# A change to a kernel

A Trainium2 kernel in raw Bass. Each change is traced through the code before it is run; then its result is given, and at the end why.

## The inputs

From the reference program:

~~~python
kernel_name = 'mk_perceiver_d2_seqx_r4_2e2080'
~~~

The reference program's inputs, by name, type and shape:

~~~text
x: float32 [1, 256, 512]
ctx_2048: float32 [1, 4096, 512]
L0_xattn_Wq: float32 [512, 512]
L0_xattn_Wk: float32 [512, 512]
L0_xattn_Wv: float32 [512, 512]
L0_attn_Wq: float32 [512, 512]
L0_attn_bq: float32 [512]
L0_attn_Bq: float32 [16, 512]
L0_attn_Aq: float32 [512, 16]
L0_attn_Wk: float32 [512, 512]
L0_attn_bk: float32 [512]
L0_attn_Bk: float32 [16, 512]
L0_attn_Ak: float32 [512, 16]
L0_attn_Wv: float32 [512, 512]
L0_attn_bv: float32 [512]
L0_attn_Bv: float32 [16, 512]
L0_attn_Av: float32 [512, 16]
L0_attn_Wo: float32 [512, 512]
L0_attn_bo: float32 [512]
L0_attn_Bo: float32 [16, 512]
L0_attn_Ao: float32 [512, 16]
L0_ffn_gate_w: float32 [16, 512]
L0_ffn_w_gate: float32 [16, 512, 352]
L0_ffn_w_up: float32 [16, 512, 352]
L0_ffn_w_down: float32 [16, 352, 512]
L0_ffn_ws_gate: float32 [512, 704]
L0_ffn_ws_up: float32 [512, 704]
L0_ffn_ws_down: float32 [704, 512]
L1_xattn_wq: float32 [512, 512]
L1_xattn_bq: float32 [512]
L1_xattn_wkv: float32 [1024, 512]
L1_xattn_bkv: float32 [1024]
L1_xattn_wp: float32 [512, 512]
L1_xattn_bp: float32 [512]
L1_attn_wq: float32 [512, 512]
L1_attn_wk: float32 [512, 128]
L1_attn_wv: float32 [512, 128]
L1_attn_wo: float32 [512, 512]
L1_ffn_wg: float32 [32, 512]
L1_ffn_w1: float32 [32, 512, 192]
L1_ffn_v1: float32 [32, 512, 192]
L1_ffn_w2: float32 [32, 192, 512]
~~~

## The kernel

This version passes the check below. Parts that the changes do not touch are left out, as marked.

~~~python
from contextlib import ExitStack
import concourse.bass as bass
import numpy as np
from concourse import mybir
F32 = mybir.dt.float32
F32R = mybir.dt.float32r
F16 = mybir.dt.float16
BF16 = mybir.dt.bfloat16
I32 = mybir.dt.int32
ALU = mybir.AluOpType
ACT = mybir.ActivationFunctionType
AX = mybir.AxisListType.X
P = 128
D = 512
NC = D // P
L = 256
NT = L // P
M = 4096
MT = M // P
LN_EPS = 1e-5
ROUND = 12582912.0
class Shared:
    pass
def stage_setup(nc, ctx, A):
    g = Shared()
    g.x = ctx.enter_context(nc.sbuf_tensor("x_res", [P, NT, D], F32))
    g.xn = ctx.enter_context(nc.sbuf_tensor("x_norm", [P, NT, D], F32))
    g.xnT = ctx.enter_context(nc.sbuf_tensor("x_norm_T", [P, NC, L], F32))
    g.ident = ctx.enter_context(nc.sbuf_tensor("ident", [P, P], F32))
    g.ident16 = ctx.enter_context(nc.sbuf_tensor("ident16", [P, P], F16))
    g.ones = ctx.enter_context(nc.sbuf_tensor("ones", [P, P], F32))
    g.zeros = ctx.enter_context(nc.sbuf_tensor("zeros", [P, 512], BF16))
    g.neg_half = ctx.enter_context(nc.sbuf_tensor("neg_half", [P, 64], F32))
    g.bank = [ctx.enter_context(nc.psum_tensor(f"bank{i}", [P, 512], F32)) for i in range(8)]
    g.norms = 0
    g.step, g.var_ready, g.rstd_ready, g.normed, g.turned = (
        ctx.enter_context(nc.semaphore("norm_" + n)) for n in ("step", "var_ready", "rstd_ready", "normed", "turned"))
    loaded = ctx.enter_context(nc.semaphore("x_loaded"))
    cleared = ctx.enter_context(nc.semaphore("ident_cleared"))
    made = ctx.enter_context(nc.semaphore("ident_made"))
    with nc.semaphore("first_of_stages") as first:
        g.stage_semaphores = range(first.num, 256)
    with nc.Block() as block:
        @block.sync
        def _(sp):
            sp.dma_start(g.x[:, :, :], A["x"]).then_inc(loaded, 16)
            sp.wait_ge(loaded, 16)
        @block.gpsimd
        def _(pool):
            pool.memset(g.ident[:, :], 0.0).then_inc(cleared, 1)
            pool.memset(g.ones[:, :], 1.0)
            pool.memset(g.neg_half[:, :], -0.5)
            pool.memset(g.zeros[:, :], 0.0)
            pool.wait_ge(cleared, 1)
            pool.affine_select(out=g.ident[:, :], in_=g.ident[:, :], compare_op=ALU.not_equal, fill=1.0,
                               base=0, pattern=[[-1, P]], channel_multiplier=1).then_inc(made, 1)
            pool.wait_ge(made, 1)
            pool.tensor_copy(g.ident16[:, :], g.ident[:, :])
    return g
def stage_layernorm(nc, g, tag, prefetch):
    with ExitStack() as ctx:
        stats = ctx.enter_context(nc.sbuf_tensor(tag + "stats", [P, NT, 6], F32))
        mv = ctx.enter_context(nc.sbuf_tensor(tag + "mean_var", [P, NT, 2], F32))
        veps = ctx.enter_context(nc.sbuf_tensor(tag + "var_eps", [P, NT], F32))
        rstd = ctx.enter_context(nc.sbuf_tensor(tag + "rstd", [P, NT], F32))
        i = g.norms
        g.norms += 1
        with nc.Block() as block:
            @block.sync
            def _(sp):
                if i:
                    sp.sem_clear(g.stage_semaphores)
                prefetch(sp)
            @block.vector
            def _(dve):
                for t in range(NT):
                    dve.bn_stats(stats[:, t, :], g.x[:, t, :]).then_inc(g.step, 1)
# ... lines 78 to 102 left out
            def _(act):
                act.wait_ge(g.turned, 2 * i + 2)
                act.activation(g.xnT[:, 2:4, :].rearrange("p c n -> p (c n)"), g.bank[1][:, :], ACT.Copy)
def stage_finish(nc, ctx, g, out):
    stored = ctx.enter_context(nc.semaphore("out_stored"))
# ... lines 108 to 112 left out
XH = 32
XHD = D // XH
XP = XH // 2
XG = XH // 4
RMS_EPS = 1e-6
class WeightSplit:
    def __init__(self, nc, ctx, tag, src, raw, hi, lo):
        self.src, self.raw, self.hi, self.lo = src, raw, hi, lo
        self.loaded = [ctx.enter_context(nc.semaphore(f"{tag}loaded{c}")) for c in range(NC)]
        self.rounded = ctx.enter_context(nc.semaphore(tag + "rounded"))
    def load(self, sp):
        for c in range(NC):
            sp.dma_start(self.raw[:, c, :], self.src[:, c, :]).then_inc(self.loaded[c], 16)
    def round(self, act, c):
        act.wait_ge(self.loaded[c], 16)
        act.activation(self.hi[:, c, :], self.raw[:, c, :], ACT.Copy).then_inc(self.rounded, 1)
    def rest(self, eng, c):
        eng.wait_ge(self.rounded, c + 1)
        return eng.tensor_tensor(self.lo[:, c, :], self.raw[:, c, :], self.hi[:, c, :].bitcast(F32), ALU.subtract)
def product3(pe, out, a, b, start, stop):
    pe.matmul(out, a[0], b[0], start=start, stop=False, skip_group_check=True)
    pe.matmul(out, a[1], b[0], start=False, stop=False, skip_group_check=True)
    return pe.matmul(out, a[0], b[1], start=False, stop=stop, skip_group_check=True)
RSQRT_STEPS = 10
def rsqrt(dve, y, x, t, done, count):
    dve.tensor_scalar(y.bitcast(I32), x.bitcast(I32), -0.5, 1597463007.0, ALU.mult, ALU.add).then_inc(done, 1)
    for i in range(3):
        dve.wait_ge(done, count + 3 * i + 1)
        dve.tensor_tensor(t, y, y, ALU.mult).then_inc(done, 1)
        dve.wait_ge(done, count + 3 * i + 2)
        dve.scalar_tensor_tensor(out=t, in0=t, scalar=-0.5, in1=x, op0=ALU.mult, op1=ALU.mult).then_inc(done, 1)
        dve.wait_ge(done, count + 3 * i + 3)
        dve.scalar_tensor_tensor(out=y, in0=t, scalar=1.5, in1=y, op0=ALU.add, op1=ALU.mult).then_inc(done, 1)
    dve.wait_ge(done, count + RSQRT_STEPS)
def heads_of(a, d):
    return a.rearrange("p (h d) -> p h d", d=d)
def stage_cross0(nc, g, A):
    with ExitStack() as ctx:
        def sb(name, shape, dt):
            return ctx.enter_context(nc.sbuf_tensor("x0_" + name, shape, dt))
        def sem(name):
            return ctx.enter_context(nc.semaphore("x0_" + name))
        q_pad = sb("q_pad", [P, XP, 2 * L], F16)
        w_hi = sb("w_hi", [P, NC, 2 * D], F32R)
        w_lo = sb("w_lo", [P, NC, 2 * D], F32R)
        ctx_raw = sb("ctx_raw", [P, 2, NC * P], F32)
        ctx_loaded = [sem("ctx_loaded0"), sem("ctx_loaded1")]
        wq = sb("wq", [P, NC, D], F32)
        q_sq = sb("q_sq", [P, NT, D], F32)
        q_ss = sb("q_ss", [P, NT, XH], F32)
        q_rs = sb("q_rs", [P, NT, XH], F32)
        q_tmp = sb("q_tmp", [P, XH], F32)
        qn = sb("qn", [P, NT, D], F32)
        q_stack = sb("q_stack", [P, NT, XH, 4, XHD], F16)
        kv_raw = sb("kv_raw", [P, NC, 2 * D], F32)
        kv = WeightSplit(nc, ctx, "x0w_", A["x0_wkvT"], kv_raw, w_hi, w_lo)
        wq_loaded = sem("wq_loaded")
        def load_context(sp, n):
            sp.dma_start(ctx_raw[:, n, :], A["ctxT"][n]).then_inc(ctx_loaded[n], 16)
        def prefetch(sp):
            sp.dma_start(wq[:, :, :], A["x0_wqT"]).then_inc(wq_loaded, 16)
            load_context(sp, 0)
            kv.load(sp)
            load_context(sp, 1)
        stage_layernorm(nc, g, "ln_x0_", prefetch)
        ctx_hi = sb("ctx_hi", [P, 2, NC * P], F32R)
        ctx_lo = sb("ctx_lo", [P, 2, NC * P], F32R)
        sq = sb("sq", [P, D], F32)
        ss = sb("ss", [P, XH], F32)
        ms = sb("ms", [P, XH], F32)
        rs = sb("rs", [P, XH], F32)
        rs_tmp = sb("rs_tmp", [P, XH], F32)
        kn = sb("kn", [P, D], F32)
        k_stack = sb("k_stack", [P, XH, 4, XHD], F16)
        keysT = sb("keysT", [P, 2, XP, P], F16)
        vals = sb("vals", [P, 2, XH, XHD + 1], F32)
        probs = sb("probs", [P, 4, 2 * L], F32)
        oT = sb("oT", [P, XG, L], F32)
        rsum = sb("rsum", [P, NT, XH], F32)
        o = sb("o", [P, NT, D], F32)
        (q_projected, q_squared, q_step, q_stacked, q_turned, q_placed, pad_cleared, w_split_even, w_split_odd) = (
            sem(n) for n in ("q_projected", "q_squared", "q_step", "q_stacked", "q_turned", "q_placed",
                             "pad_cleared", "w_split_even", "w_split_odd"))
        (ctx_hi_ready, ctx_split, consts_ready, k_projected, v_projected, k_squared, k_step, k_scaled, k_stacked,
         turned_a, turned_b, keys_a_ready, keys_b_ready, vals_ready, scores_ready, probs_ready, pv_done) = (
             sem(n) for n in (
                 "ctx_hi_ready", "ctx_split", "consts_ready", "k_projected", "v_projected", "k_squared", "k_step",
                 "k_scaled", "k_stacked", "turned_a", "turned_b", "keys_a_ready", "keys_b_ready", "vals_ready",
                 "scores_ready", "probs_ready", "pv_done"))
        oT_ready, oT_turned, rsum_ready, o_ready = (sem(n) for n in ("oT_ready", "oT_turned", "rsum_ready",
                                                                    "o_ready"))
        acc, s_bank, k_bank, v_bank = g.bank[0:4], g.bank[4:6], g.bank[6], g.bank[7]
        SCORE_BANKS, PROB_GROUPS = 2, 2
        K_AT = {0: (0, 1), 1: (2,), 2: (3,)}
        V_AT = {3: (0,), 4: (1,), 5: (2,), 6: (3,)}
        SQUARE_AFTER, VALUES_AFTER = 5, 13
        TURN_A, TURN_B = 7, 1
        K_STEPS = RSQRT_STEPS + 2
        def turns(eng, body):
            body(0, 0, True, True, first=True)
            with eng.Fori(0, MT // 2 - 2) as i:
                body(2 * i + 1, 1, True, True)
                body(2 * i + 2, 0, True, True)
            body(MT - 3, 1, True, True)
            body(MT - 2, 0, True, False)
            body(MT - 1, 1, False, False)
        with nc.Block() as block:
            @block.sync
            def _(sp):
                with sp.Fori(0, MT // 2 - 1) as i:
                    for u in range(2):
                        sp.wait_ge(ctx_split, 2 * i + u + 1)
                        sp.dma_start(ctx_raw[:, u, :], A["ctxT"][2 * i + u + 2]).then_inc(ctx_loaded[u], 16)
            @block.gpsimd
            def _(pool):
                pool.memset(vals[:, :, :, XHD:XHD + 1], 1.0).then_inc(consts_ready, 1)
                pool.memset(q_pad[:, :, :].rearrange("p a n -> p (a n)").bitcast(F32), 0.0).then_inc(pad_cleared, 1)
                for c in (1, 3):
                    kv.rest(pool, c).then_inc(w_split_odd, 1)
            @block.tensor
            def _(pe):
                def project(n, s, c, half):
                    if c == 0 and half == 0:
                        pe.wait_ge(ctx_split, n + 1)
                    a = [b[:, s, c * P:(c + 1) * P] for b in (ctx_hi, ctx_lo)]
                    w = [b[:, c, half * D:(half + 1) * D] for b in (w_hi, w_lo)]
                    last = product3(pe, (k_bank, v_bank)[half][:, :], a, w, c == 0, c == NC - 1)
                    if c == NC - 1:
                        last.then_inc((k_projected, v_projected)[half], 1)
                def turn(n, half):
                    if half:
                        pe.wait_ge(vals_ready, n + 1)
                    else:
                        pe.wait_ge(k_stacked, n + 1)
                    bank = (k_bank, v_bank)[half][:, :].bitcast(F16)
                    for i in range(XP // 2):
                        p = half * (XP // 2) + i
                        last = pe.transpose(bank[:, i * P:(i + 1) * P], k_stack[:, 2 * p:2 * p + 2, :, :].rearrange("p h s d -> p (h s d)"),
                                            g.ident16[:, :])
                    last.then_inc((turned_a, turned_b)[half], 1)
                def values(T, u, grp):
                    pe.wait_ge(probs_ready, 16 * T + 2 * grp + 2 + SCORE_BANKS)
                    for q in range(4):
                        p, a = 2 * grp + q // 2, q % 2
                        last = pe.matmul(acc[grp // 2][32 * q:32 * q + XHD + 1, (grp % 2) * L:(grp % 2 + 1) * L],
                                         vals[:, u, 4 * grp + q, :], probs[:, p % 4, a * L:(a + 1) * L],
                                         start=False, stop=False, skip_group_check=True)
                    last.then_inc(pv_done, 1)
                pe.wait_ge(wq_loaded, 16)
                for t in range(NT):
                    for c in range(NC):
                        last = pe.matmul(s_bank[t][:, :], g.xnT[:, c, t * P:(t + 1) * P], wq[:, c, :],
                                         start=(c == 0), stop=(c == NC - 1))
                    last.then_inc(q_projected, 1)
                for half in range(2):
                    for c in range(NC):
                        if half == 0:
                            pe.wait_ge((w_split_even, w_split_odd)[c % 2], c // 2 + 1)
                        project(0, 0, c, half)
                pe.wait_ge(q_stacked, NT)
                for p in range(XP):
                    o16 = acc[p // 4][:, :].bitcast(F16)
                    for t in range(NT):
                        last = pe.transpose(o16[:, (p % 4) * L + t * P:(p % 4) * L + (t + 1) * P],
                                            q_stack[:, t, 2 * p:2 * p + 2, :, :].rearrange("p h s d -> p (h s d)"),
                                            g.ident16[:, :])
                    if p % 4 == 3:
                        last.then_inc(q_turned, 1)
                turn(0, 0)
                pe.wait_ge(q_placed, 8)
                for b in acc:
                    pe.matmul(b[:, :], g.zeros[:, 0:P], g.zeros[:, :], start=True, stop=False,
                              skip_group_check=True)
                pe.wait_ge(consts_ready, 1)
                def body(T, u, prep, split, first=False):
                    for grp in range(XP // 2):
                        if grp == 0:
                            pe.wait_ge(keys_a_ready, T + 1)
                        if grp == TURN_B:
                            turn(T, 1)
                        if grp == 3:
                            pe.wait_ge(keys_b_ready, T + 1)
                        for b in range(2):
                            j = 2 * grp + b
                            pe.wait_ge(probs_ready, 16 * T + j + 1)
                            pe.matmul(s_bank[b][:, :], keysT[:, u, j, :], q_pad[:, j, :], start=True,
                                      stop=True).then_inc(scores_ready, 1)
                        if prep:
                            for c in K_AT.get(grp, ()):
                                project(T + 1, 1 - u, c, 0)
                            for c in V_AT.get(grp, ()):
                                project(T + 1, 1 - u, c, 1)
                            if grp == TURN_A:
                                turn(T + 1, 0)
                        if grp >= 1:
                            values(T, u, grp - 1)
                        elif not first:
                            values(T - 1, 1 - u, XP // 2 - 1)
                turns(pe, body)
                values(MT - 1, 1, XP // 2 - 1)
            @block.scalar
            def _(act):
                def square(n):
                    act.wait_ge(k_projected, n + 1)
                    act.activation(sq[:, :], k_bank[:, :], ACT.Square).then_inc(k_squared, 1)
                def take_values(n, s):
                    act.wait_ge(v_projected, n + 1)
                    act.activation(vals[:, s, :, 0:XHD], heads_of(v_bank[:, :], XHD), ACT.Copy).then_inc(vals_ready, 1)
                act.sem_inc(probs_ready, SCORE_BANKS)
                kv.round(act, 0)
                kv.round(act, 1)
                for t in range(NT):
                    act.wait_ge(q_projected, t + 1)
                    act.activation(q_sq[:, t, :], s_bank[t][:, :], ACT.Square).then_inc(q_squared, 1)
                    kv.round(act, 2 + t)
                square(0)
                take_values(0, 0)
                act.wait_ge(pad_cleared, 1)
                for b in range(4):
                    act.wait_ge(q_turned, b + 1)
                    v = acc[b][:, :].bitcast(F16).rearrange("p (a n) -> p a n", a=4)
                    act.activation(q_pad[0:64, 4 * b:4 * b + 4, 0:L], v[0:64], ACT.Copy).then_inc(q_placed, 1)
                def body(T, u, prep, split, first=False):
                    for j in range(XP):
                        act.wait_ge(scores_ready, 16 * T + j + 1)
                        if j % 2 == 0:
                            act.wait_ge(pv_done, 8 * T + j // 2 + 1)
                        act.activation(probs[:, j % 4, :], s_bank[j % 2][:, :], ACT.Exp).then_inc(probs_ready, 1)
                        if prep and j == SQUARE_AFTER:
                            square(T + 1)
                        if prep and j == VALUES_AFTER:
                            take_values(T + 1, 1 - u)
                turns(act, body)
            @block.vector
            def _(dve):
                def split_ctx(n, s):
                    dve.wait_ge(ctx_loaded[s], 16 * (n // 2 + 1) if isinstance(n, int) else n * 8 + 16 - 8 * s)
                    dve.tensor_copy(ctx_hi[:, s, :], ctx_raw[:, s, :]).then_inc(ctx_hi_ready, 1)
                    dve.wait_ge(ctx_hi_ready, n + 1)
                    dve.tensor_tensor(ctx_lo[:, s, :], ctx_raw[:, s, :], ctx_hi[:, s, :].bitcast(F32),
                                      ALU.subtract).then_inc(ctx_split, 1)
                def stack(n):
                    dve.wait_ge(k_squared, n + 1)
                    dve.tensor_reduce(ss[:, :], heads_of(sq[:, :], XHD), AX, ALU.add).then_inc(k_step, 1)
                    dve.wait_ge(k_step, K_STEPS * n + 1)
                    dve.tensor_scalar(ms[:, :], ss[:, :], 1.0 / XHD, RMS_EPS, ALU.mult, ALU.add).then_inc(k_step, 1)
                    dve.wait_ge(k_step, K_STEPS * n + 2)
                    rsqrt(dve, rs[:, :], ms[:, :], rs_tmp[:, :], k_step, K_STEPS * n + 2)
                    scale = rs[:, :].unsqueeze(2).to_broadcast([P, XH, XHD])
                    k3 = heads_of(kn[:, :], XHD)
                    raw3 = heads_of(k_bank[:, :], XHD)
                    dve.tensor_tensor(k_stack[:, :, 0, :], raw3, scale, ALU.mult).then_inc(k_scaled, 1)
                    dve.tensor_tensor(k3, raw3, scale, ALU.mult).then_inc(k_scaled, 1)
                    dve.wait_ge(k_scaled, 3 * n + 2)
                    dve.tensor_tensor(k_stack[:, :, 2, :], k3, k_stack[:, :, 0, :],
                                      ALU.subtract).then_inc(k_scaled, 1)
                    dve.wait_ge(k_scaled, 3 * n + 3)
                    dve.tensor_copy(k_stack[:, :, 1::2, :], k_stack[:, :, 0::2, :]).then_inc(k_stacked, 1)
                def take_keys_a(n, s):
                    dve.wait_ge(turned_a, n + 1)
                    dve.tensor_copy(keysT[:, s, 0:XP // 2, :].rearrange("p a n -> p (a n)"),
                                    k_bank[:, :].bitcast(F16)).then_inc(keys_a_ready, 1)
                def take_keys_b(n, s):
                    dve.wait_ge(turned_b, n + 1)
                    dve.tensor_copy(keysT[:, s, XP // 2:XP, :].rearrange("p a n -> p (a n)"),
                                    v_bank[:, :].bitcast(F16)).then_inc(keys_b_ready, 1)
                dve.sem_inc(pv_done, PROB_GROUPS)
                split_ctx(0, 0)
                kv.rest(dve, 0).then_inc(w_split_even, 1)
                for t in range(NT):
                    count = t * (RSQRT_STEPS + 5)
                    dve.wait_ge(q_squared, t + 1)
                    dve.tensor_reduce(q_ss[:, t, :], heads_of(q_sq[:, t, :], XHD), AX, ALU.add).then_inc(q_step, 1)
                    dve.wait_ge(q_step, count + 1)
                    dve.tensor_scalar(q_ss[:, t, :], q_ss[:, t, :], XHD * RMS_EPS, None, ALU.add).then_inc(q_step, 1)
                    dve.wait_ge(q_step, count + 2)
                    rsqrt(dve, q_rs[:, t, :], q_ss[:, t, :], q_tmp[:, :], q_step, count + 2)
                    scale = q_rs[:, t, :].unsqueeze(2).to_broadcast([P, XH, XHD])
                    q3 = heads_of(qn[:, t, :], XHD)
                    raw3 = heads_of(s_bank[t][:, :], XHD)
                    dve.tensor_tensor(q_stack[:, t, :, 0, :], raw3, scale, ALU.mult).then_inc(q_step, 1)
                    dve.tensor_tensor(q3, raw3, scale, ALU.mult).then_inc(q_step, 1)
                    dve.wait_ge(q_step, count + RSQRT_STEPS + 4)
                    dve.tensor_tensor(q_stack[:, t, :, 1, :], q3, q_stack[:, t, :, 0, :],
                                      ALU.subtract).then_inc(q_step, 1)
                    dve.wait_ge(q_step, count + RSQRT_STEPS + 5)
                    dve.tensor_copy(q_stack[:, t, :, 2:4, :], q_stack[:, t, :, 0:2, :]).then_inc(q_stacked, 1)
                    if t == 0:
                        kv.rest(dve, 2).then_inc(w_split_even, 1)
                stack(0)
                dve.wait_ge(pad_cleared, 1)
                for b in range(4):
                    dve.wait_ge(q_turned, b + 1)
                    v = acc[b][:, :].bitcast(F16).rearrange("p (a n) -> p a n", a=4)
                    dve.tensor_copy(q_pad[64:128, 4 * b:4 * b + 4, L:2 * L], v[64:128]).then_inc(q_placed, 1)
                take_keys_a(0, 0)
                split_ctx(1, 1)
                def body(T, u, prep, split, first=False):
                    take_keys_b(T, u)
                    if split:
                        dve.wait_ge(v_projected, T + 1)
                        split_ctx(T + 2, u)
                    if prep:
                        stack(T + 1)
                        take_keys_a(T + 1, 1 - u)
                turns(dve, body)
        with nc.Block() as block:
            @block.scalar
            def _(act):
                for b in range(4):
                    act.activation(oT[:, 2 * b:2 * b + 2, :].rearrange("p a n -> p (a n)"), g.bank[b][:, :],
                                   ACT.Copy).then_inc(oT_ready, 1)
            @block.tensor
            def _(pe):
                for t in range(NT):
                    for grp in range(XG):
                        if t == 0 and grp % 2 == 0:
                            pe.wait_ge(oT_ready, grp // 2 + 1)
                        last = pe.transpose(g.bank[4 + 2 * t + grp // 4][:, (grp % 4) * P:(grp % 4 + 1) * P],
                                            oT[:, grp, t * P:(t + 1) * P], g.ident[:, :])
                    last.then_inc(oT_turned, 1)
            @block.vector
            def _(dve):
                for t in range(NT):
                    dve.wait_ge(oT_turned, t + 1)
                    for i in range(2):
                        v = g.bank[4 + 2 * t + i][:, :].rearrange("p (h d) -> p h d", d=32)
                        dve.reciprocal(rsum[:, t, 16 * i:16 * i + 16], v[:, :, XHD]).then_inc(rsum_ready, 1)
                for t in range(NT):
                    for i in range(2):
                        v = g.bank[4 + 2 * t + i][:, :].rearrange("p (h d) -> p h d", d=32)
                        dve.wait_ge(rsum_ready, 2 * NT)
                        dve.tensor_tensor(o[:, t, i * L:(i + 1) * L].rearrange("p (h d) -> p h d", d=XHD),
                                          v[:, :, 0:XHD],
                                          rsum[:, t, 16 * i:16 * i + 16].unsqueeze(2).to_broadcast([P, 16, XHD]),
                                          ALU.mult).then_inc(o_ready, 1)
                dve.wait_ge(o_ready, 2 * NT)
                dve.tensor_tensor(g.x[:, :, :], g.x[:, :, :], o[:, :, :], ALU.add)
def attention_core(nc, g, tag, pairs, scale, q_of, k_of, pv_of, mask, outT):
    LAG, TAKE_LAG, S_BANKS, SLOTS = 4, 2, 4, 5
    items = pairs * NT
    with ExitStack() as ctx:
        def sb(name, shape, dt):
            return ctx.enter_context(nc.sbuf_tensor(tag + name, shape, dt))
        def sem(name):
            return ctx.enter_context(nc.semaphore(tag + name))
        masked = sb("masked", [P, SLOTS, 2, L], F32) if mask is not None else None
        probs = sb("probs", [P, SLOTS, 2, L], F32)
# ... lines 461 to 465 left out
        (scores_ready, masked_ready, peak_ready, shift_ready, exps_ready, inverse_ready, probs_a_ready, probs_b_ready, turned,
         probsT_ready, pv_done) = (sem(n) for n in ("scores_ready", "masked_ready", "peak_ready", "shift_ready",
                                                    "exps_ready", "inverse_ready", "probs_a_ready", "probs_b_ready", "turned",
                                                    "probsT_ready", "pv_done"))
        with nc.Block() as block:
            @block.tensor
            def _(pe):
                def turn(i):
# ... lines 474 to 477 left out
                    for kt in range(NT):
                        for a in range(2):
                            n = kt * 2 + a
                            last = pe.transpose(g.bank[4 + i % 2][:, n * P:(n + 1) * P],
                                                probs[:, i % SLOTS, a, kt * P:(kt + 1) * P], g.ident[:, :])
# ... lines 483 to 489 left out
                for i in range(items + LAG + 1):
                    if i < items:
                        if i >= S_BANKS:
                            pe.wait_ge(exps_ready, 2 * (i - S_BANKS) + 2)
                        pe.matmul(g.bank[i % S_BANKS][:, :], q_of(i // 2, i % 2), k_of(i // 2),
                                  start=True, stop=True).then_inc(scores_ready, 1)
# ... lines 496 to 501 left out
            def _(dve):
                def scores_of(i):
                    return g.bank[i % S_BANKS][:, :].rearrange("p (a k) -> p a k", a=2)
                def hide(i):
                    dve.wait_ge(scores_ready, i + 1)
# ... lines 507 to 511 left out
                def find_peak(i):
                    if mask is None:
                        dve.wait_ge(scores_ready, i + 1)
# ... lines 515 to 525 left out
                def divide(i):
                    dve.wait_ge(inverse_ready, i + 1)
                    dve.tensor_scalar(probs[:, i % SLOTS, 1, :], probs[:, i % SLOTS, 1, :],
# ... lines 529 to 544 left out
            def _(pool):
                for i in range(items):
                    pool.wait_ge(inverse_ready, i + 1)
                    pool.tensor_scalar(probs[:, i % SLOTS, 0, :], probs[:, i % SLOTS, 0, :],
                                       inverse[:, i, 0:1], None, ALU.mult).then_inc(probs_a_ready, 1)
            @block.scalar
            def _(act):
                def exps(i):
# ... lines 553 to 555 left out
                    for a in range(2):
                        s = (masked[:, i % SLOTS, a, :] if mask is not None
                             else g.bank[i % S_BANKS][:, a * L:(a + 1) * L])
                        act.activation(probs[:, i % SLOTS, a, :], s, ACT.Exp, bias=shift[:, i, a:a + 1],
                                       scale=scale, accum_out=total[:, i, a:a + 1]).then_inc(exps_ready, 1)
                def take(i):
# ... lines 562 to 565 left out
                    act.activation(probsT[:, p % 2, :, :, t * P:(t + 1) * P],
                                   g.bank[4 + t][:, :].rearrange("p (k a n) -> p k a n", k=NT, a=2),
                                   ACT.Copy).then_inc(probsT_ready, 1)
# ... lines 569 to 574 left out
                act.activation(outT[:, 2:4, :].rearrange("p c n -> p (c n)"), g.bank[7][:, :], ACT.Copy)
A_H, A_HD, RANK, LORA = 16, 32, 16, 0.5
def stage_attn0(nc, g, A):
    with ExitStack() as ctx:
        def sb(name, shape, dt):
            return ctx.enter_context(nc.sbuf_tensor("a0_" + name, shape, dt))
        def sem(name):
            return ctx.enter_context(nc.semaphore("a0_" + name))
# ... lines 583 to 592 left out
        down_loaded, up_loaded, low_made, low_cleared, pad_cleared, q_done, k_done, v_done, lowo_made = (
            sem(n) for n in ("down_loaded", "up_loaded", "low_made", "low_cleared", "pad_cleared", "q_done",
# ... lines 595 to 601 left out
        with nc.Block() as block:
            @block.gpsimd
            def _(pool):
                pool.memset(low[:, :, :], 1.0).then_inc(low_cleared, 1)
                pool.memset(k_pad[:, :, :], 0.0).then_inc(pad_cleared, 1)
# ... lines 607 to 633 left out
            def _(dve):
# ... lines 635 to 639 left out
                dve.wait_ge(pad_cleared, 1)
# ... lines 641 to 647 left out
            def _(act):
                act.wait_ge(q_done, 1)
                for b in range(2):
                    act.activation(qT[:, 2 * b:2 * b + 2, :].rearrange("p c n -> p (c n)"), g.bank[4 + b][:, :],
                                   ACT.Copy)
                act.wait_ge(v_done, 1)
                for t in range(NT):
                    act.activation(v[:, t, :], g.bank[t][:, :], ACT.Copy)
# ... lines 656 to 690 left out
def stage_attn1(nc, g, A):
    with ExitStack() as ctx:
        def sb(name, shape, dt):
            return ctx.enter_context(nc.sbuf_tensor("a1_" + name, shape, dt))
        def sem(name):
            return ctx.enter_context(nc.semaphore("a1_" + name))
# ... lines 697 to 700 left out
        rows = sb("rows", [P, 8], F32)
# ... lines 702 to 709 left out
        def prefetch(sp):
# ... lines 711 to 713 left out
            sp.dma_start(rows[:, :], A["rows16"]).then_inc(rows_loaded, 16)
        stage_layernorm(nc, g, "ln_a1_", prefetch)
        with nc.Block() as block:
# ... lines 717 to 741 left out
            def _(dve):
                dve.wait_ge(rows_loaded, 16)
                dve.wait_ge(k_done, 1)
                for h in range(0, B_H // 2):
                    m, j = h // 8, h % 8
                    dve.tensor_scalar(k_pad[:, h, :], g.bank[6 + m // 2][:, (m % 2) * L:(m % 2 + 1) * L],
                                      rows[:, j:j + 1], None, ALU.mult)
            @block.scalar
            def _(act):
                act.wait_ge(rows_loaded, 16)
                act.wait_ge(k_done, 1)
                for h in range(B_H // 2, B_H):
                    m, j = h // 8, h % 8
                    act.activation(k_pad[:, h, :], g.bank[6 + m // 2][:, (m % 2) * L:(m % 2 + 1) * L],
                                   ACT.Copy, scale=rows[:, j:j + 1])
                act.wait_ge(q_done, 1)
                for b in range(2):
                    act.activation(qT[:, 2 * b:2 * b + 2, :].rearrange("p c n -> p (c n)"), g.bank[4 + b][:, :],
                                   ACT.Copy, scale=B_HD ** -0.5)
                act.wait_ge(v_cleared, 1)
                act.wait_ge(v_done, 1)
                for t in range(NT):
                    act.activation(v[:, t, :, 1, :], g.bank[t][:, 0:P].rearrange("p (h d) -> p h d", d=B_HD),
                                   ACT.Copy)
# ... lines 766 to 811 left out
def stage_cross1(nc, g, A):
    with ExitStack() as ctx:
        def sb(name, shape, dt, c=ctx):
            return c.enter_context(nc.sbuf_tensor("x1_" + name, shape, dt))
        def sem(name):
            return ctx.enter_context(nc.semaphore("x1_" + name))
# ... lines 818 to 832 left out
        with ExitStack() as c1:
# ... lines 834 to 855 left out
            with nc.Block() as block:
# ... lines 857 to 862 left out
                def _(dve):
# ... lines 864 to 886 left out
                    for j in range(4):
                        r = slice(32 * j, 32 * j + 32)
# ... lines 889 to 916 left out
                def _(act):
                    for b in range(2):
                        act.wait_ge(x_turned, b + 1)
                        act.activation(xqT[:, 2 * b:2 * b + 2, :].rearrange("p c n -> p (c n)"), g.bank[b][:, :],
                                       ACT.Copy).then_inc(x_copied, 1)
                    for c in range(NC):
                        kv.round(act, c)
                    for i, dst in enumerate((wqT, wpT)):
                        for c in range(NC):
                            act.wait_ge(w_turned, NC * i + c + 1)
                            act.activation(dst[:, c, :], g.bank[4 + c][:, :], ACT.Copy).then_inc(w_copied, 1)
        with ExitStack() as c2:
# ... lines 929 to 935 left out
            ctx_hi_ready, ctx_split, unit_done, unit_taken, keys_hi_ready, scores_ready, scores_read = (
                sem(n) for n in ("ctx_hi_ready", "ctx_split", "unit_done", "unit_taken", "keys_hi_ready",
                                 "scores_ready", "scores_read"))
# ... lines 939 to 945 left out
            with nc.Block() as block:
                @block.sync
                def _(sp):
# ... lines 949 to 961 left out
                    for rows, src in enumerate((qT_hi, qT_hi, qT_lo)):
                        for j in range(4):
                            sp.dma_start(q_stack[32 * rows:32 * rows + 32, j::4, :].bitcast(F32),
# ... lines 965 to 990 left out
                def _(pe):
# ... lines 992 to 1014 left out
                    def body(k, u, prep, more):
                        pe.wait_ge(keys_hi_ready, 2 * k + 2)
                        for i in range(2 * UNITS * STEPS):
                            h, t = i // 2, i % 2
                            pe.wait_ge(scores_read, 32 * k + i + 1)
                            pe.matmul(g.bank[i % BANKS][:, :], q_hi[:, h, t * P:(t + 1) * P],
                                      keys_hi[:, u, h // 4, :], start=True, stop=True).then_inc(scores_ready, 1)
# ... lines 1022 to 1026 left out
                def _(act):
                    act.sem_inc(unit_taken, UNITS)
                    def take(n, s, u, w, stored):
# ... lines 1030 to 1037 left out
                        else:
                            act.activation(vals[:, bass.ds(2 * n + w - 2, 1), :].rearrange("p a n -> p (a n)"),
                                           g.bank[4 + w][:, :], ACT.Copy).then_inc(unit_taken, 1)
                        if w == 2:
# ... lines 1042 to 1044 left out
                            act.activation(keys_hi[:, u, :, s * 2 * P:(s + 1) * 2 * P], keys[:, s, :, :],
                                           ACT.Copy).then_inc(keys_hi_ready, 1)
                    def body(k, u, prep, more):
                        if prep:
                            act.wait_ge(scores_ready, 32 * k + 1)
# ... lines 1050 to 1057 left out
                def _(dve):
# ... lines 1059 to 1064 left out
                    def body(k, u, prep, more):
                        for i in range(32):
# ... lines 1067 to 1072 left out
                            dve.wait_ge(scores_ready, 32 * k + i + 1)
# ... lines 1074 to 1085 left out
        def load_keys(sp, n, s):
            for rows, part in enumerate((0, 1, 0)):
                sp.dma_start(k_stack[Y_HD * rows:Y_HD * (rows + 1), s, :, :].bitcast(F32)
                             .rearrange("d (c j) n -> d c j n", j=4),
                             keys_dram[n, part].rearrange("(j d) c n -> d c j n", j=4)).then_inc(k_loaded[s], 16)
        with nc.sbuf_tensor("x1_peak", [P, NT, Y_H], F32) as peak, nc.sbuf_tensor("x1_peakT", [Y_H, L], F32R) as peakT:
            peak_found, peak_turned, peak_taken, peak_placed = (
                sem(n) for n in ("peak_found", "peak_turned", "peak_taken", "peak_placed"))
            with nc.Block() as block:
# ... lines 1095 to 1112 left out
                def _(act):
                    act.activation(k_stack[3 * Y_HD:3 * Y_HD + 1, 1, :, :].rearrange("p h (a n) -> p (h a) n", n=P),
                                   g.ones[3 * Y_HD:3 * Y_HD + 1, :].unsqueeze(1).to_broadcast([1, 2 * Y_H, P]),
                                   ACT.Copy)
# ... lines 1117 to 1123 left out
        with ExitStack() as c4:
            v_now = sb("v_now", [P, 2, D], F32, c4)
            PE_SUMS = (2, 3)
            RING, LAG, BANKS = Y_PAIRS, 4, 4
            probs = sb("probs", [P, RING, 2 * L], F32, c4)
            v_ready, s_ready, probs_ready, pv_done, added = (
                sem(n) for n in ("v_ready", "s_ready", "probs_ready", "pv_done", "added"))
# ... lines 1131 to 1139 left out
            with nc.Block() as block:
# ... lines 1141 to 1160 left out
                def _(dve):
                    def body(T, v, first, prep):
                        for p in range(Y_PAIRS):
                            if p in PE_SUMS:
                                continue
                            dve.wait_ge(probs_ready, 8 * T + p + 1 + BANKS)
                            if first:
                                dve.tensor_copy(sums[:, p, :], probs[:, p, :]).then_inc(added, 1)
                                continue
                            dve.wait_ge(added, adds_before(T, p) + 1 - ADDS)
                            dve.tensor_tensor(sums[:, p, :], sums[:, p, :], probs[:, p, :], ALU.add).then_inc(added, 1)
# ... lines 1172 to 1174 left out
                def _(act):
                    def body(T, v, first, prep):
                        for p in range(Y_PAIRS):
# ... lines 1178 to 1182 left out
                            act.activation(probs[:, p, :], g.bank[p % BANKS][:, :], ACT.Exp).then_inc(probs_ready, 1)
                    act.sem_inc(probs_ready, BANKS)
                    turns(act, body)
                @block.tensor
                def _(pe):
# ... lines 1188 to 1195 left out
                    def values(n, p, u):
                        for a in range(2):
                            h = 2 * p + a
                            grp, q = h // 4, h % 4
                            last = pe.matmul(g.bank[4 + grp // 2][32 * q:32 * q + 32, (grp % 2) * L:(grp % 2 + 1) * L],
                                             v_now[:, u, h * Y_HD:(h + 1) * Y_HD], probs[:, p, a * L:(a + 1) * L],
                                             start=False, stop=False, skip_group_check=True)
                        if p in PE_SUMS:
                            last = add_up(p, probs)
                        last.then_inc(pv_done, 1)
                    def body(T, v, first, prep):
# ... lines 1207 to 1209 left out
                        for p in range(0, Y_PAIRS, 2):
                            n = 8 * T + p
                            for b in range(2):
                                pe.wait_ge(probs_ready, n + b + 1)
# ... lines 1214 to 1221 left out
                            if p >= LAG or not first:
                                pe.wait_ge(probs_ready, n - LAG + 2 + BANKS)
# ... lines 1224 to 1230 left out
                    pe.wait_ge(probs_ready, 8 * MT + BANKS)
# ... lines 1232 to 1237 left out
        with ExitStack() as c5:
# ... lines 1239 to 1251 left out
            with nc.Block() as block:
# ... lines 1253 to 1257 left out
                def _(act):
                    for dst, b in ((oT, 4), (sT, 6)):
                        for i in range(2):
                            act.activation(dst[:, 2 * i:2 * i + 2, :].rearrange("p a n -> p (a n)"),
                                           g.bank[b + i][:, :], ACT.Copy).then_inc(acc_taken, 1)
                    for b in range(2):
                        act.wait_ge(o_turned, b + 1)
                        act.activation(oqT[:, 2 * b:2 * b + 2, :].rearrange("p c n -> p (c n)"), g.bank[4 + b][:, :],
                                       ACT.Copy).then_inc(o_taken, 1)
# ... lines 1267 to 1313 left out
def stage_moe(nc, g, A, tag, experts, best, hidden, shared, normalise):
# ... lines 1315 to 1319 left out
    rows = [slice(0, w) for w in widths]
    if PACKED:
        rows[-1] = slice(P // 2, P // 2 + widths[-1])
    PAD = 8 - best
    with ExitStack() as ctx:
        def sb(name, shape, dt, c=ctx):
            return c.enter_context(nc.sbuf_tensor(tag + name, shape, dt))
        def sem(name):
            return ctx.enter_context(nc.semaphore(tag + name))
# ... lines 1329 to 1360 left out
        def load_down(sp, e, u):
# ... lines 1362 to 1364 left out
            if FULL < FC:
                sp.dma_start(dn_raw[rows[-1], u, FULL, :], d[FULL * P:hidden]).then_inc(dn_loaded[u], 16)
# ... lines 1367 to 1378 left out
        with nc.Block() as block:
# ... lines 1380 to 1387 left out
            def down_parts(b, u):
                yield b[:, u, 0:FULL, :]
                if FULL < FC:
                    yield b[rows[-1], u, FULL, :]
            @block.scalar
            def _(act):
                def round_up(u, c):
                    act.activation(gu_hi[:, u, c, :], gu_raw[:, u, c, :], ACT.Copy).then_inc(gu_rounded, 1)
                def round_down(u, loaded):
                    act.wait_ge(dn_loaded[u], loaded)
                    for dst, src in zip(down_parts(dn_hi, u), down_parts(dn_raw, u)):
                        last = act.activation(dst, src, ACT.Copy)
                    last.then_inc(w_rounded, 1)
                def activate(e, f):
                    act.wait_ge(gu_done, FC * e + f + 1)
                    act.wait_ge(h_ready, FC * e + f + 1)
                    act.activation(silu[rows[f], f, :], gu_bank[f][0:widths[f], 0:L],
                                   ACT.Silu).then_inc(silu_ready, 1)
                act.activation(x_hi[:, :, :], g.xnT[:, :, :], ACT.Copy).then_inc(x_rounded, 1)
# ... lines 1407 to 1410 left out
                for t in range(NT):
                    act.activation(scores[:, t, 0:experts], logits[t], ACT.Exp,
# ... lines 1413 to 1450 left out
            def _(dve):
# ... lines 1452 to 1485 left out
                def hide(e, u, f):
                    r = rows[f]
# ... lines 1488 to 1525 left out
            def _(pe):
# ... lines 1527 to 1544 left out
                def down(e, u):
                    pe.wait_ge(w_split, e + 1)
                    pe.wait_ge(h_split, FC * e + FC)
                    for t in range(NT):
                        pe.wait_ge(y_added, 2 * e + t + 1)
                        for f in range(FC):
                            last = product3(pe, y_bank[2 * u + t][:, :],
                                            [b[rows[f], u, f, t * P:(t + 1) * P] for b in (h_hi, h_lo)],
                                            [b[rows[f], u, f, :] for b in (dn_hi, dn_lo)], f == 0, f == FC - 1)
# ... lines 1554 to 1637 left out
~~~

## The check

Each version is built for the chip and then run in the instruction-level simulator with its race detector on. The run must end, and the outputs must be finite and agree with the reference within bounds. A version can fail by a data race, a semaphore race, a deadlock, NaN or inf, wrong values, a read of memory that it has not written, or a refusal by the build. The simulator fills memory that was never written with NaN and refuses most reads of bytes that still belong to an earlier tile.

## Change 1, to the kernel above

~~~diff
--- before.py
+++ after.py
@@ -31,7 +31,8 @@
     g.ones = ctx.enter_context(nc.sbuf_tensor("ones", [P, P], F32))
     g.zeros = ctx.enter_context(nc.sbuf_tensor("zeros", [P, 512], BF16))
     g.neg_half = ctx.enter_context(nc.sbuf_tensor("neg_half", [P, 64], F32))
-    g.bank = [ctx.enter_context(nc.psum_tensor(f"bank{i}", [P, 512], F32)) for i in range(8)]
+    g.psum = ctx.enter_context(nc.psum_tensor("psum", [P, 8, 512], F32))
+    g.bank = [g.psum[:, i, :] for i in range(8)]
     g.norms = 0
     g.step, g.var_ready, g.rstd_ready, g.normed, g.turned = (
         ctx.enter_context(nc.semaphore("norm_" + n)) for n in ("step", "var_ready", "rstd_ready", "normed", "turned"))
@@ -152,7 +153,7 @@
             return ctx.enter_context(nc.sbuf_tensor("x0_" + name, shape, dt))
         def sem(name):
             return ctx.enter_context(nc.semaphore("x0_" + name))
-        q_pad = sb("q_pad", [P, XP, 2 * L], F16)
+        q_rows = sb("q_rows", [P, XP, L], F16)
         w_hi = sb("w_hi", [P, NC, 2 * D], F32R)
         w_lo = sb("w_lo", [P, NC, 2 * D], F32R)
         ctx_raw = sb("ctx_raw", [P, 2, NC * P], F32)
@@ -190,9 +191,9 @@
         oT = sb("oT", [P, XG, L], F32)
         rsum = sb("rsum", [P, NT, XH], F32)
         o = sb("o", [P, NT, D], F32)
-        (q_projected, q_squared, q_step, q_stacked, q_turned, q_placed, pad_cleared, w_split_even, w_split_odd) = (
+        (q_projected, q_squared, q_step, q_stacked, q_turned, q_placed, w_split_even, w_split_odd) = (
             sem(n) for n in ("q_projected", "q_squared", "q_step", "q_stacked", "q_turned", "q_placed",
-                             "pad_cleared", "w_split_even", "w_split_odd"))
+                             "w_split_even", "w_split_odd"))
         (ctx_hi_ready, ctx_split, consts_ready, k_projected, v_projected, k_squared, k_step, k_scaled, k_stacked,
          turned_a, turned_b, keys_a_ready, keys_b_ready, vals_ready, scores_ready, probs_ready, pv_done) = (
              sem(n) for n in (
@@ -226,7 +227,6 @@
             @block.gpsimd
             def _(pool):
                 pool.memset(vals[:, :, :, XHD:XHD + 1], 1.0).then_inc(consts_ready, 1)
-                pool.memset(q_pad[:, :, :].rearrange("p a n -> p (a n)").bitcast(F32), 0.0).then_inc(pad_cleared, 1)
                 for c in (1, 3):
                     kv.rest(pool, c).then_inc(w_split_odd, 1)
             @block.tensor
@@ -279,7 +279,7 @@
                     if p % 4 == 3:
                         last.then_inc(q_turned, 1)
                 turn(0, 0)
-                pe.wait_ge(q_placed, 8)
+                pe.wait_ge(q_placed, 4)
                 for b in acc:
                     pe.matmul(b[:, :], g.zeros[:, 0:P], g.zeros[:, :], start=True, stop=False,
                               skip_group_check=True)
@@ -295,8 +295,11 @@
                         for b in range(2):
                             j = 2 * grp + b
                             pe.wait_ge(probs_ready, 16 * T + j + 1)
-                            pe.matmul(s_bank[b][:, :], keysT[:, u, j, :], q_pad[:, j, :], start=True,
-                                      stop=True).then_inc(scores_ready, 1)
+                            for a in range(2):
+                                rows = slice(64 * a, 64 * a + 64)
+                                last = pe.matmul(s_bank[a][:, b * L:(b + 1) * L], keysT[rows, u, j, :],
+                                                 q_rows[rows, j, :], start=True, stop=True)
+                            last.then_inc(scores_ready, 1)
                         if prep:
                             for c in K_AT.get(grp, ()):
                                 project(T + 1, 1 - u, c, 0)
@@ -327,17 +330,17 @@
                     kv.round(act, 2 + t)
                 square(0)
                 take_values(0, 0)
-                act.wait_ge(pad_cleared, 1)
-                for b in range(4):
+                for b in (0, 2):
                     act.wait_ge(q_turned, b + 1)
-                    v = acc[b][:, :].bitcast(F16).rearrange("p (a n) -> p a n", a=4)
-                    act.activation(q_pad[0:64, 4 * b:4 * b + 4, 0:L], v[0:64], ACT.Copy).then_inc(q_placed, 1)
+                    act.activation(q_rows[:, 4 * b:4 * b + 4, :].rearrange("p a n -> p (a n)"),
+                                   acc[b][:, :].bitcast(F16), ACT.Copy).then_inc(q_placed, 1)
                 def body(T, u, prep, split, first=False):
                     for j in range(XP):
                         act.wait_ge(scores_ready, 16 * T + j + 1)
                         if j % 2 == 0:
                             act.wait_ge(pv_done, 8 * T + j // 2 + 1)
-                        act.activation(probs[:, j % 4, :], s_bank[j % 2][:, :], ACT.Exp).then_inc(probs_ready, 1)
+                        act.activation(probs[:, j % 4, :].rearrange("p (a n) -> p a n", a=2),
+                                       g.psum[:, 4:6, (j % 2) * L:(j % 2 + 1) * L], ACT.Exp).then_inc(probs_ready, 1)
                         if prep and j == SQUARE_AFTER:
                             square(T + 1)
                         if prep and j == VALUES_AFTER:
@@ -400,11 +403,10 @@
                     if t == 0:
                         kv.rest(dve, 2).then_inc(w_split_even, 1)
                 stack(0)
-                dve.wait_ge(pad_cleared, 1)
-                for b in range(4):
+                for b in (1, 3):
                     dve.wait_ge(q_turned, b + 1)
-                    v = acc[b][:, :].bitcast(F16).rearrange("p (a n) -> p a n", a=4)
-                    dve.tensor_copy(q_pad[64:128, 4 * b:4 * b + 4, L:2 * L], v[64:128]).then_inc(q_placed, 1)
+                    dve.tensor_copy(q_rows[:, 4 * b:4 * b + 4, :].rearrange("p a n -> p (a n)"),
+                                    acc[b][:, :].bitcast(F16)).then_inc(q_placed, 1)
                 take_keys_a(0, 0)
                 split_ctx(1, 1)
                 def body(T, u, prep, split, first=False):
~~~

### Trace

1. The hunks in order:
 - Eight PSUM tensors become `g.psum` [P, 8, 512] F32, with `g.bank[i]` as views.
 - `q_pad` [P, 16, 512] F16 becomes `q_rows` [P, 16, 256] F16.
 - Semaphore `pad_cleared` of cross0 goes.
 - The Pool memset of `q_pad` goes.
 - PE waits `q_placed` for 4 instead of 8.
 - The score matmul becomes two 64-row matmuls per pair, into `s_bank[a]` (banks 4 and 5), columns `b * L`.
 - ACT places queries from `acc` 0 and 2 whole, and its Exp reads `g.psum[:, 4:6, (j % 2) * L:...]`.
 - DVE places queries from `acc` 1 and 3.

2. PSUM size and views. 8 * 512 * 4 = 16384 bytes per partition, which is all of PSUM, as the eight tensors took before. Each `g.psum[:, i, :]` is 2048 bytes at offset 2048 * i, so each view is exactly one bank. `g.bank[i][:, :]` slices a two-dimensional view, and `.bitcast(F16)` gives 1024 halves. No matmul output crosses a bank: the widest is 512 columns, and a score output is 256 columns at column 0 or 256.

3. Is `q_rows` fully written without the memset? `acc[b]` as F16 is [P, 1024], filled by eight transposes of 128 columns: p = 4b to 4b+3, t = 0 and 1, at `(p % 4) * L + t * P`. ACT copies b = 0 and 2 into pairs 0–3 and 8–11; DVE copies b = 1 and 3 into pairs 4–7 and 12–15. All 16 pairs on all 128 partitions are written. The four increments of `q_placed` meet `pe.wait_ge(q_placed, 4)`, in either arrival order. That closes it. The query placement is also bank-clean, since ACT and DVE now read different banks and `q_turned >= b + 1` follows the last transpose into bank b.

4. Does the wait on `pad_cleared` protect anything else? Pool's other product before it was the ones column of `vals`. PE reads `vals` after `pe.wait_ge(consts_ready, 1)`, and ACT writes only columns 0:XHD. Pool's `kv.rest` has its own wait on `rounded`. Closed.

5. Are the products the same? A transpose of `(h s d)` puts head 2p on rows 0–63 and head 2p+1 on rows 64–127. Formerly the zeros kept head 2p in columns 0:L and head 2p+1 in L:2L. Now `rows = slice(64 * a, 64 * a + 64)` contracts exactly one head, and head a goes to bank 4+a. Exp reads [P, 2, 256] with dimension a over the banks and writes `probs[:, j % 4, :]` viewed `p (a n) -> p a n`. `values` reads `probs[:, p % 4, a * L:(a + 1) * L]`, the same head order. Input and output shapes agree, so the numbers are right if the accesses are ordered.

6. Legality on PE: both operands start at partition 0 or 64 together, both are F16, and the moving size is 256. The row tiles for a = 0 and a = 1 can run concurrently, and, with nothing ordering them, these two must not write one bank. Here a = 0 always writes bank 4 and a = 1 always bank 5, so that pairing holds. `start=True` at b = 1 clears the bits of columns 0:L too, but not data, and the b = 0 product is already a complete single-matmul group. Closed. One increment on the second matmul covers the first, since the Trainium skill's TensorE page says matmuls complete in program order.

7. Who holds banks 4 and 5 while PE writes the next pair? PE waits `pe.wait_ge(probs_ready, 16 * T + j + 1)`; ACT starts with `act.sem_inc(probs_ready, SCORE_BANKS)`, a gift of 2.
 - T = 0, j = 0: needs 1, has 2. PE writes banks 4 and 5, columns 0:256. `scores_ready` becomes 1.
 - T = 0, j = 1: needs 2, has 2, with no Exp finished. PE writes banks 4 and 5, columns 256:512.
 - ACT for j = 0 waits `scores_ready >= 1` and `pv_done >= 1` (DVE gave 2), then reads columns 0:256 of banks 4 and 5.
 
 Does anything put that read after the j = 1 matmuls? ACT waits for `scores_ready` 1, not 2. Does anything put the j = 1 matmuls after the read? They require `probs_ready` 2, which the gift meets. The two are unordered in both directions.

8. Could timing keep them apart later? After j = 1, PE runs the prep work for T+1 where present (none for K_AT at grp 1 until c = 2), and `turn(T, 1)` at grp 1. For j = 2 PE waits `probs_ready >= 3`, met when Exp 0 ends. ACT then goes to Exp 1 as soon as `scores_ready >= 2`, reading columns 256:512 of both banks. PE writes columns 0:256 of both banks for j = 2. Exp 1 would give 4, which PE does not ask for. In a middle trip, T = 5: j = 6 needs 87, which is 2 + 80 + 5, so Exp 5 of that trip may still be running while PE writes the other half of its banks. The last trip, T = 31, j = 15 needs 512 = 2 + 496 + 14, so Exp 14 may be running while PE writes for j = 15.

9. Are the bytes shared? No: the halves are disjoint in columns. Are the banks and partitions shared? Yes, 128 partitions of banks 4 and 5 on both sides. The old code read `s_bank[j % 2]` while PE filled the other bank, so the gift of 2 stood for two whole banks. Now each pair uses half of both, and the same count frees only columns. The Trainium skill's PSUM page states that a TensorE write and a ScalarE access on one bank and quadrant at once raise `PSUM_COLLISION`, disjoint columns included, and that the guard must be by bank.

10. Remaining places. `s_bank[t]` holds q projections read by ACT and DVE; the `q_stacked >= NT` wait stands before all score matmuls. DVE's `reciprocal` in the next block reads banks 4 and 5 for t = 0 while PE may transpose into 6 and 7, unchanged and separate. `v_bank` and `k_bank` keep their waits. SBUF shrinks by 8 KiB per partition.

11. Weighing: values, space, initialization and semaphore counts close. No wait cycle appears, since PE and ACT keep their old thresholds. What stays open is PE writing banks 4 and 5 while ACT's Exp reads the other half of them, first possible at T = 0 between the j = 1 matmuls and Exp 0, and then recurring at each pair. The check counts a PSUM bank conflict as a data race. The forecast is a race report at the first score pairs of cross0; the residual doubt is whether the detector compares banks or only bytes.

Verdict before the run: it fails with a data race (chance of passing: 14 in 100).

### Result

The version failed with a data race.

~~~text
PsumBankConflict: PSUM bank conflict (core 0): Activation READ(psum) and the earlier PE WRITE(psum) both use PSUM bank 4, partitions 0-31, and nothing orders them: the earlier instruction is PE instruction #87 and engine Activation is only synchronized with PE instructions through #86.
Prior Instruction I-268 :  PE Matmult wait:S[x0_probs_ready]>=2 out=[dt.float32@psum_set+2304:[[4096, 128], [1, 256]]] in=[dt.float16@x0_q_rows_set+256:[[4096, 64], [1, 256]], dt.float16@x0_keysT_set+128:[[4096, 64], [1, 128]]] start_tensor_calc=True stop_tensor_calc=True tile_size=(64, 128) tile_position=(0, 0) 
Current Instruction I-1143 : ACT Activation wait:S[x0_pv_done]>=1 out=[dt.float32@x0_probs_set:[[2048, 128], [1, 512]]] in=[dt.float32@psum_set+2048:[[4096, 128], [512, 2], [1, 256]], 0, 1, 0] func=ActivationFunctionType.Exp  update:S[x0_probs_ready]++1
~~~

## Trying a fix

Steps 7 and 9 found this. PE instruction #87, waiting `x0_probs_ready`>=2 and met by the gift, writes bank 4 at 2304. The Exp reads from 2048, ordered only through #86. A repair must hand over banks 4 and 5 once per group of two pairs, both ways.

~~~diff
--- before.py
+++ after.py
@@ -295,5 +295,5 @@
                         for b in range(2):
                             j = 2 * grp + b
-                            pe.wait_ge(probs_ready, 16 * T + j + 1)
+                            pe.wait_ge(probs_ready, 16 * T + 2 * grp + 2)
                             for a in range(2):
                                 rows = slice(64 * a, 64 * a + 64)
@@ -337,5 +337,5 @@
                 def body(T, u, prep, split, first=False):
                     for j in range(XP):
-                        act.wait_ge(scores_ready, 16 * T + j + 1)
+                        act.wait_ge(scores_ready, 16 * T + 2 * (j // 2) + 2)
                         if j % 2 == 0:
                             act.wait_ge(pv_done, 8 * T + j // 2 + 1)
~~~

Each Exp now follows all four matmuls of its group, and the next group follows both Exps. Row tiles still keep separate banks. The new risk is a wait cycle: Exp of group g needs `values` of g-2, issued at g-1, before the scores of g, so none closes. The projections that `square` and `take_values` await follow scores PE can issue. A fault in later code hidden by the first remains possible, but a pass is likely. Chance of passing: 88 in 100.

The patched version passed the check.

The pass confirms that ordering banks 4 and 5 both ways clears the conflict; it was not run on a chip. The patch cures the fault and keeps the 64-row products. It gives up the overlap of a group's score matmuls with any Exp. "Must hand over banks 4 and 5 once per group of two pairs" is too strong: by the code, `16 * T + j + 2` in PE's wait alone would order them pair by pair. Neither edit was tested alone.

## Why change 1 failed

The rule is that a TensorE write and a ScalarE access may not meet in one PSUM bank and quadrant, even at disjoint columns. It comes from the Trainium skill's page "PSUM — Partial Sum Buffer". Before the change each pair had a whole `s_bank[b]`, so the credit of 2 covered two separate banks, and pair 2 waited for 3, the end of Exp 0.

On a chip. A chip would be exposed too: the PSUM page reports `PSUM_COLLISION` with mostly wrong reads when the two overlap. That run was not made.

The trace in hindsight. Step 7 decided it, with exactly the reported pair, and step 9 supplied the bank rule.

Step 8 is false in "none for K_AT at grp 1 until c = 2": `K_AT` is `{0: (0, 1), 1: (2,), 2: (3,)}`, so projections of c = 0 and 1 already follow j = 1 in group 0. They come after the faulty write and alter nothing.

Step 11 is false in "PE and ACT keep their old thresholds": PE's `q_placed` wait went from 8 to 4, as step 3 itself had matched to four increments. In the failing version the thresholds on `scores_ready`, `probs_ready` and `pv_done` did stay; the patched version raises those of PE on `probs_ready` and of ACT on `scores_ready` for the first pair of each group.

The result settles step 11's doubt: the detector compares banks, not only bytes. Step 2's claim that no matmul output crosses a bank also covers other stages, whose lines are partly left out; the steps that decided the result rest on printed lines.

To carry over. When a change lays successive work items across halves of the same PSUM banks while a semaphore credit stays at the number of banks, check that the credit still frees whole banks. Disjoint columns do not separate a TensorE write from a ScalarE read.
